# A change to a kernel

A Trainium2 kernel in raw Bass. Each change is traced through the code before it is run; then its result is given, and at the end why.

## The inputs

From the reference program:

~~~python
kernel_name = 'mk_flamingo_gated_d1_seqx_r4_ba3ac8'
~~~

The reference program's inputs, by name, type and shape:

~~~text
x: float32 [32, 128, 512]
ctx_2048: float32 [32, 128, 512]
g_xattn: float32 [1]
g_ffn: float32 [1]
L0_xattn_Wq: float32 [128, 128]
L0_xattn_bq: float32 [128]
L0_xattn_Wk: float32 [128, 128]
L0_xattn_bk: float32 [128]
L0_xattn_Wv: float32 [128, 128]
L0_xattn_bv: float32 [128]
L0_ffn_rms_weight: float32 [512]
L0_ffn_router_w: float32 [512, 8]
L0_ffn_w_gate: float32 [8, 512, 256]
L0_ffn_w_up: float32 [8, 512, 256]
L0_ffn_w_down: float32 [8, 256, 512]
L0_ffn_sw_gate: float32 [512, 256]
L0_ffn_sw_up: float32 [512, 256]
L0_ffn_sw_down: float32 [256, 512]
~~~

## The kernel

This version passes the check below. Parts that the changes do not touch are left out, as marked.

~~~python
import struct
from contextlib import ExitStack
import concourse.bass as bass
from concourse import mybir
F32 = mybir.dt.float32
BF16 = mybir.dt.bfloat16
F32R = mybir.dt.float32r
ALU = mybir.AluOpType
ACT = mybir.ActivationFunctionType
I32 = mybir.dt.int32
AX_X = mybir.AxisListType.X
P = 128
HEADS = 8
DH = P // HEADS
L = 512
KT = L // P
LN_EPS = 1e-5
RMS_EPS = 1e-6
DMA = 16
HI, MID, LO = range(3)
LOW = 1
STORED = ((LO, MID, HI), (HI, MID, LO))
FIRST = ((MID, HI, HI), (HI, HI, MID))
SECOND = ((LO, MID, HI), (HI, MID, LO))
def runs(parts):
    out = []
    for at, part in enumerate(parts):
        if out and part == out[-1][1] + out[-1][2]:
            out[-1][2] += 1
        else:
            out.append([at, part, 1])
    return out
def stored_runs(parts, n):
    return runs([STORED[n].index(part) for part in parts[n]])
READS = 2 * sum(len(stored_runs(parts, n)) for parts in (FIRST, SECOND) for n in range(2))
STACK = 3 * DH
LANE = P // 2
SHIFTED = LANE + STACK
STEPS = HEADS * KT
PROJECT_AT = {24: (3, 0), 28: (3, 1), 8: (2, 2)}
EVAC_AT = {25: (3, 0), 29: (3, 1), 9: (2, 2)}
HIGH_AT = (27, 31)
MAX_AT = (19, 3)
VALUES_LATE = 3
TURN_TOKENS_AT = 12
LOGITS_AT = 16
MOMENTS2_AT = 10
MOMENTS_AT = 27
RECIP_AT = 16
GROUP = 4
EXPERTS = 8
FF = 256
CHUNKS = L // P
IN_RING, OUT_RING = 5, 2
ARENA = 34112
W_ROWS = CHUNKS + FF // P
TWO_ONES = struct.unpack("f", struct.pack("I", 0x3F803F80))[0]
FIRST_BITS = 0x5F3759DF
X_AHEAD = 7
SLOTS = 4
IN_PLACE = SLOTS - 1
EARLY = 3
STAGE_AT = 15
LOADED = 2 * W_ROWS * DMA
CHUNK = 4
SPARES = 3
SPARE = SPARES * P
QUIET_AT = 20
SHARED_PARTS_AT = range(1, 19, 3)
FIRST_TOKENS_AT = 20
FIRST_JOB_AT = 24
EXP_SLOT = 26
COUNT_SLOT = 31
TAKEN = -3.0e38
class Arena:
    def __init__(self, tensor, start=0):
        self.tensor, self.at = tensor, start
    def take(self, words, dtype=F32):
        view = self.tensor[:, self.at:self.at + words]
        self.at += words
        return view if dtype == F32 else view.bitcast(dtype)
def build(nc, x_d, ctx_d, g_xattn_d, g_ffn_d, wq_d, bq_d, wk_d, bk_d, wv_d, bv_d, rms_d, router_d, w_d, out_d):
    B = x_d.shape[0]
    T = B * P
    NT = 2 * B + EXPERTS - 1
    es = ExitStack()
    with es:
        def sem(name):
            return es.enter_context(nc.semaphore(name))
        def sb(name, shape, dt=F32):
            return es.enter_context(nc.sbuf_tensor(name, shape, dt))
        def psum(name, shape, dt=F32):
            return es.enter_context(nc.psum_tensor(name, shape, dt))
        def dram(name, shape, dt):
            return nc.dram_tensor(name, shape, dt, kind="Internal").ap()
        xs = sb("xs", [P, B, L])
        with ExitStack() as tiles:
            tiles.enter_context(nc.sbuf_tensor("below_raw", [P, 2 * (SLOTS - 1), W_ROWS, L], F32))
            raw_expert = tiles.enter_context(nc.sbuf_tensor("raw_expert", [P, W_ROWS, L], F32))
            shared_hi = tiles.enter_context(nc.sbuf_tensor("shared_hi", [P, W_ROWS, L], F32R))
            tiles.enter_context(nc.sbuf_tensor("below_shared_lo", [P, ARENA - 2 * SLOTS * W_ROWS * L - W_ROWS * L], F32))
            shared_lo = tiles.enter_context(nc.sbuf_tensor("shared_lo", [P, W_ROWS, L], F32R))
        with ExitStack() as tiles:
            tiles.enter_context(nc.sbuf_tensor("below_early", [P, 2 * IN_PLACE - 2, W_ROWS, L], F32))
            early = [[tiles.enter_context(nc.sbuf_tensor(f"early_{part}{i}", [P, CHUNKS, P], F32R))
                      for part in ("hi", "lo")] for i in range(EARLY)]
            early_act_parts = [[tiles.enter_context(nc.sbuf_tensor(f"early_act_{part}{i}", [P, FF // P, P], F32R))
                                for part in ("hi", "lo")] for i in range(2)]
            early_act = [tiles.enter_context(nc.sbuf_tensor(f"early_act{i}", [P, FF], F32))[:] for i in range(2)]
        with ExitStack() as tiles:
            def under(name, shape, dt=F32R):
                return tiles.enter_context(nc.sbuf_tensor(name, shape, dt))
# ... lines 113 to 121 left out
        q_stack = [a.take(HEADS * L // 2, BF16).rearrange("p (h l) -> p h l", h=HEADS) for _ in range(3)]
        probs = [a.take(GROUP * L).rearrange("p (j l) -> p j l", j=GROUP) for _ in range(3)]
        k_stack = [a.take(HEADS * L // 2, BF16).rearrange("p (h l) -> p h l", h=HEADS) for _ in range(3)]
# ... lines 125 to 154 left out
        C = CHUNK * EXPERTS
        N_CHUNKS = B // CHUNK
        REGION = B * P
        MAP_TILES = EXPERTS * B + EXPERTS - 1
        def by_token(v):
            return v.rearrange("p (t e) -> p t e", e=EXPERTS)
        def by_expert(v):
            return v.rearrange("p (e t) -> p e t", e=EXPERTS)
# ... lines 163 to 169 left out
        mv = sb("mv", [P, B, 2])
        rstd = sb("rstd", [P, B])
        nmr = sb("nmr", [P, B])
        row_max = [sb(f"row_max{i}", [P, HEADS * KT]) for i in range(2)]
        m_rows = [sb(f"m_rows{i}", [GROUP * KT, 2, P], BF16) for i in range(2)]
        mv2 = sb("mv2", [P, B, 2])
        arg = sb("arg", [P, B])
        half_i = sb("half_i", [P, B], I32)
        r2 = sb("r2", [P, B])
        nmr2 = sb("nmr2", [P, B])
        newton = sb("newton", [P, 1])
        w_router = sb("w_router", [P, CHUNKS, EXPERTS])
        before = sb("before", [P, P], BF16)
        ones = sb("ones", [P, P], BF16)
        route = sb("route", [P, 12 * C])
        a = Arena(route)
        left, r_tmp, place, *pick = (a.take(C) for _ in range(5))
        rank, restart = a.take(C), a.take(C)
        counts = a.take(2 * C)
        top = a.take(8 * CHUNK).rearrange("p (n b) -> p n b", n=8)
        base, region, le_e = (a.take(EXPERTS) for _ in range(3))
# ... lines 191 to 212 left out
        M_PAIRS = 2
        turning = [banks[0], banks[1], banks[7]]
        LAST_TURNING = 2
        m_ps = [m_banks[:, 2 * i:2 * i + 2, :] for i in range(M_PAIRS)]
        pv_ps = banks[6]
        bank_of = {}
        parts_d = [[dram(f"parts_{n}{i}", (3, DH, HEADS, L), BF16) for i in range(2)] for n in "kq"]
        pv_d = dram("pv_d", (HEADS, 2 * DH, L), F32)
        rden_d = dram("rden_d", (HEADS, L), F32)
        h_d = dram("h_d", (T + SPARE, L), F32)
        ht_d = dram("ht_d", (B, P, L), F32)
        map_d = dram("map_d", (MAP_TILES * P, 2), F32)
        split_d = dram("split_d", (EXPERTS - IN_PLACE, 2, P, W_ROWS, L), F32)
        s_first = sem("s_first")
        s_const = sem("s_const")
        s_setup = sem("s_setup")
        s_ones = sem("s_ones")
        s_blank = [sem(f"s_blank{i}") for i in range(3)]
        s_x = [sem(f"s_xin{i}") for i in range(4)]
        s_ctx = [sem(f"s_ctx{i}") for i in range(2)]
        s_dve = sem("s_dve")
        s_rstd = sem("s_rstd")
        s_tanh = sem("s_tanh")
        s_gate = sem("s_gate")
# ... lines 237 to 241 left out
        s_part = sem("s_part")
        s_wr = [sem(f"s_wr{i}") for i in range(2)]
        s_rd = [sem(f"s_rd{i}") for i in range(3)]
        s_ms = sem("s_ms")
        s_mx = sem("s_mx")
# ... lines 247 to 306 left out
        G_PS = banks[4:6]
        Y_PS = banks[2:4]
        T_PS = banks[0:2]
        A_PS = banks[6]
        R_PS = banks[7]
        JOBS = B + NT
        def tokens_of(j):
            return early[j % EARLY] if j < B else h_parts[j % 2]
        def act_of(j):
            return early_act[j % 2] if j < B else routed_act[j % 2]
        def act_parts_of(j):
            return early_act_parts[j % 2] if j < B else act_parts[j % 2]
        def flat(v):
            return v[:].rearrange("p c n -> p (c n)")
        STAGED = [(e, r) for e in range(IN_PLACE, EXPERTS) for r in range(W_ROWS)]
        PLACED_JOBS = {0: range(7, 13), 13: range(20, 26), 26: range(B + 1, B + 7)}
        LOAD_AT = {j + r: (e, r) for e, j in enumerate(PLACED_JOBS) for r in range(W_ROWS)}
        SHARED_ROWS = {B - 5: (5,), B - 4: (4, 3), B - 3: (2, 1), B - 2: (0,)}
        PLACED_AT = {j: (e, r) for e, jobs in enumerate(PLACED_JOBS.values()) for r, j in enumerate(jobs)}
        CHOICES_AT = 10
        EXP_AT = 12
        COUNT_AT = 13
        PLACES_AT = 14
        TABLE_AT = 16
        MOMENTS_JOB = 6
        TURN_AT = 24
        n_const = 4
        TURNS = range(-3, B)
        ROUTER_JOBS = {0: B - 3, 4: B - 2, 9: B - 1}
        def is_b(b):
            return 0 <= b < B
        block = es.enter_context(nc.Block())
        def middle_rows(stack):
            return stack[LANE // 2:LANE, :, :].rearrange("p h l -> p (h l)").bitcast(F32)
        def lane(v, a):
            return v.rearrange("p (g a j) l -> p a g (j l)", g=2, a=2)[:, a, :, :]
        @block.sync
        def _(sp):
            def load(dst, src):
                sp.dma_start(dst, src).then_inc(s_const, DMA)
            def spare(rows):
                return rows.unsqueeze(1).broadcast_to([P, SPARES, L])
            def load_x(b):
                if b >= 4:
                    sp.wait_ge(s_rstd, b - 3)
                sp.dma_start(xs[:, b, :], x_d[b]).then_inc(s_x[b % 4], DMA)
            def load_ctx(b):
                if b >= 2:
                    sp.wait_ge(s_proj, 3 * (b - 2) + 3)
                sp.dma_start(ctx_in[b % 2], ctx_d[b]).then_inc(s_ctx[b % 2], DMA)
            def load_first(dst, src):
                sp.dma_start(dst, src).then_inc(s_first, DMA)
            load_ctx(0)
            load_first(wk[:], wk_d)
# ... lines 361 to 368 left out
            for b in range(1, X_AHEAD - 3):
                load_x(b)
            def write(b, n, part):
                if b >= 2 and part == HI:
                    sp.wait_ge(s_rd[(b - 2) % 3], READS * DMA * ((b - 2) // 3 + 1))
                if part == HI:
                    sp.wait_ge(s_hi, 2 * b + n + 1)
                else:
                    sp.wait_ge(s_part, 4 * b + 2 * n + part)
                sp.dma_start(parts_d[n][b % 2][STORED[n].index(part)].rearrange("d h l -> h d l"), parts[n][part]
                             ).then_inc(s_wr[n], DMA)
            def read(b, n):
                sp.wait_ge(s_wr[n], 3 * DMA * (b + 1))
                if b >= 3 and n == 0:
                    sp.wait_ge(s_es, STEPS * (b - 2))
                if b < 3 and n == 0:
                    sp.wait_ge(s_blank[b], 2)
                src = parts_d[n][b % 2]
                stack = (k_stack, q_stack)[n][b % 3]
                for a in range(2):
                    for row, parts_at in ((LANE * a, FIRST), (LANE * (1 - a), SECOND)):
                        for at, part, k in stored_runs(parts_at, n):
                            sp.dma_start(lane(stack[row + at * DH:row + (at + k) * DH, :, :], a),
                                         lane(src[part:part + k].rearrange("t d h l -> (t d) h l"), a)
                                         ).then_inc(s_rd[b % 3], DMA)
            def store_values(b):
                sp.wait_ge(s_u, 2 * b + 2)
                sp.wait_ge(s_fin, 2 * DMA * b)
                sp.dma_start(pv_d.rearrange("(g h) e l -> (h e) g l", g=2), pv_sb).then_inc(s_w, DMA)
            def load_denominators(b):
                sp.wait_ge(s_w, DMA * (b + 1))
                if b:
                    sp.wait_ge(s_rc, b)
                sp.dma_start(den_c, pv_d[:, DH, :].rearrange("h (c w) -> h c w", c=DH)).then_inc(s_sc, DMA)
            def store_reciprocals(b):
                sp.wait_ge(s_rc, b + 1)
                sp.dma_start(rden_d, rden_c).then_inc(s_r, DMA)
            def load_values(b):
                sp.wait_ge(s_r, DMA * (b + 1))
                if b:
                    sp.wait_ge(s_x2, b)
                sp.dma_start(pv_rden, rden_d.unsqueeze(1).broadcast_to([HEADS, DH, L])).then_inc(s_fin, DMA)
                sp.dma_start(pv_num, pv_d[:, 0:DH, :]).then_inc(s_fin, DMA)
            def store_tokens(b):
                sp.wait_ge(s_h, b + 1)
                sp.dma_start(h_d[b * P:(b + 1) * P, :], tok).then_inc(s_hst, DMA)
                if b == 0:
                    sp.dma_start(h_d[T:T + SPARE, :].rearrange("(k p) l -> p k l", p=P), spare(tok)).then_inc(s_hst, DMA)
            def store_turned(b):
                sp.wait_ge(s_hf, b + 1)
                sp.dma_start(ht_d[b], tok_t).then_inc(s_hts, DMA)
            def load_staged(k):
                e, r = STAGED[k]
                if k:
                    sp.wait_ge(s_sl, k)
                sp.dma_start(staged_raw, w_d[1 + e, :, r, :]).then_inc(s_raw, DMA)
            def store_staged(k):
                e, r = STAGED[k]
                for part, done in enumerate((s_sh, s_sl)):
                    sp.wait_ge(done, k + 1)
                    sp.dma_start(split_d[e - IN_PLACE, part, :, r, :], staged[part][:].bitcast(F32)).then_inc(s_sst, DMA)
            def source(j):
                sp.wait_ge(s_hts, DMA * (j + 1))
                if j >= 2:
                    sp.wait_ge(s_hr, j - 1)
                sp.dma_start(h_t[j % 2], ht_d[j].rearrange("p n -> p n")).then_inc(s_src[j % 2], DMA)
            def row(b, half):
                sp.wait_ge(s_mr, 2 * b + half + 1)
                for n in range(2):
                    sp.dma_start(q_stack[b % 3][STACK + n:STACK + n + 1, half * GROUP:(half + 1) * GROUP, :],
                                    m_rows[half][:, n, :]).then_inc(s_row[half], DMA)
            for i in TURNS:
                if is_b(i + 2):
                    write(i + 2, 1, HI)
                if is_b(i):
                    row(i, 1)
                if is_b(i - 1):
                    store_values(i - 1)
                if is_b(i + 2):
                    read(i + 2, 0)
                    write(i + 2, 1, MID)
                    write(i + 2, 1, LO)
                if is_b(i - 1):
                    load_denominators(i - 1)
                if is_b(i + 4) and i + 4 >= 2:
                    load_ctx(i + 4)
                if is_b(i - 3):
                    store_turned(i - 3)
                if is_b(i - 1):
                    store_reciprocals(i - 1)
                if is_b(i + 2):
                    read(i + 2, 1)
                if is_b(i + 1):
                    row(i + 1, 0)
                if is_b(i - 1):
                    load_values(i - 1)
# ... lines 465 to 472 left out
                if is_b(i + 3):
                    for part in (HI, MID, LO):
                        write(i + 3, 0, part)
                for r in SHARED_ROWS.get(i, ()):
                    if r == 2:
# ... lines 478 to 490 left out
            def load_expert(e, r):
                if e and r == 0:
                    sp.wait_ge(s_wrt, W_ROWS * e)
                sp.dma_start(raw_expert[:, r, :], w_d[1 + e, :, r, :]).then_inc(s_praw, DMA)
            def replace_expert(e):
                if e == IN_PLACE:
                    sp.wait_ge(s_wrt, W_ROWS * IN_PLACE)
                    sp.wait_ge(s_eid, 1)
                    sp.wait_ge(s_sst, 2 * DMA * len(STAGED))
                else:
                    sp.wait_ge(s_wrt, W_ROWS * IN_PLACE + LOADED * (e - IN_PLACE))
                    last = sp.value_load(slot_end[0:1, e - SLOTS:e - SLOTS + 1], min_val=B, max_val=JOBS)
                    sp.wait_ge(s_dn, last)
                landed = W_ROWS * IN_PLACE + LOADED * (e - IN_PLACE)
                for r in range(W_ROWS):
                    if r:
                        sp.wait_ge(s_wrt, landed + 2 * DMA * r)
                    for part in range(2):
                        sp.dma_start(w_ring[:, e % SLOTS, part, r, :].bitcast(F32), split_d[e - IN_PLACE, part, :, r, :]
                                     ).then_inc(s_wrt, DMA)
            for j in range(B + 3):
# ... lines 512 to 542 left out
        def _(pool):
            links = [0]
            def link(ins):
                links[0] += 1
                ins.then_inc(s_pool, 1)
                pool.wait_ge(s_pool, links[0])
            link(nc.gpsimd.memset(ident[:], 0.0))
            nc.gpsimd.affine_select(out=ident[:], in_=ident[:], compare_op=ALU.not_equal, fill=1.0, base=0,
                                    pattern=[[-1, P]], channel_multiplier=1).then_inc(s_setup, 1)
            def refine(r, b):
                for _ in range(3):
                    link(nc.gpsimd.tensor_scalar(newton[:], r, r, arg[:, b:b + 1], ALU.mult, ALU.mult))
                    link(nc.gpsimd.tensor_scalar(newton[:], newton[:], -0.5, 1.5, ALU.mult, ALU.add))
                    link(nc.gpsimd.tensor_tensor(r, r, newton[:], ALU.mult))
            def normalise(b):
                pool.wait_ge(s_rstd, b + 1)
                refine(rstd[:, b:b + 1], b)
                link(nc.gpsimd.tensor_scalar(nmr[:, b:b + 1], mv[:, b, 0:1], rstd[:, b:b + 1], -1.0,
                                             ALU.mult, ALU.mult))
                if b >= 2:
                    pool.wait_ge(s_proj, 3 * (b - 2) + 2)
                nc.gpsimd.tensor_scalar(xn[b % 2], xs[:, b, :], rstd[:, b:b + 1], nmr[:, b:b + 1],
                                        ALU.mult, ALU.add).then_inc(s_xn, 1)
            def split(b, n):
                pool.wait_ge(s_hi, 2 * b + n + 1)
                pool.wait_ge(s_part, 4 * b + 2 * n)
                pool.wait_ge(s_wr[n], 3 * DMA * b)
                hi, mid, lo = parts[n]
                nc.gpsimd.tensor_tensor(mid, proj[n], hi, ALU.subtract).then_inc(s_part, 1)
                link(nc.gpsimd.tensor_tensor(rest, proj[n], hi, ALU.subtract))
                pool.wait_ge(s_part, 4 * b + 2 * n + 1)
                nc.gpsimd.tensor_tensor(lo, rest, mid, ALU.subtract).then_inc(s_part, 1)
                pool.wait_ge(s_part, 4 * b + 2 * n + 2)
            def add_attention(b):
                pool.wait_ge(s_fin, 2 * DMA * (b + 1))
                if b == 0:
                    pool.wait_ge(s_gate, 1)
                link(nc.gpsimd.tensor_tensor(pv_num, pv_num, pv_rden, ALU.mult))
                link(nc.gpsimd.tensor_scalar(pv_num, pv_num, tgates[:, 0:1], tg_bv[:], ALU.mult, ALU.add))
                nc.gpsimd.tensor_tensor(xs[:, b, :], xs[:, b, :], pv_num, ALU.add).then_inc(s_x2, 1)
                pool.wait_ge(s_x2, b + 1)
            link(nc.gpsimd.memset(before[:], 0.0))
# ... lines 585 to 596 left out
            def tokens(b):
                pool.wait_ge(s_guess, b + 1)
                r = r2[:, b:b + 1]
                refine(r, b)
                link(nc.gpsimd.tensor_scalar(nmr2[:, b:b + 1], mv2[:, b, 0:1], r, -1.0, ALU.mult, ALU.mult))
                if b:
                    pool.wait_ge(s_tr, b)
                    pool.wait_ge(s_hst, DMA * (b + 1))
                else:
                    pool.wait_ge(s_wnorm, 2 * DMA)
                link(nc.gpsimd.tensor_scalar(tok, xs[:, b, :], r, nmr2[:, b:b + 1], ALU.mult, ALU.add))
                nc.gpsimd.tensor_tensor(tok, tok, w_rms, ALU.mult).then_inc(s_h, 1)
                pool.wait_ge(s_h, b + 1)
            def staged_low(k):
                pool.wait_ge(s_sh, k + 1)
                if k:
                    pool.wait_ge(s_sst, 2 * DMA * k)
                nc.gpsimd.tensor_tensor(staged[LOW][:], staged_raw, staged[HI][:].bitcast(F32), ALU.subtract
                                        ).then_inc(s_sl, 1)
            def scatter(b):
                if b == 0:
                    pool.wait_ge(s_map0, 3 * DMA)
                pool.wait_ge(s_slot, b // CHUNK + 1)
                for k in range(2):
                    nc.gpsimd.indirect_dma_start(
                        map_d, bass.IndirectOffsetOnAxis(ap=slots[:, k, b:b + 1], axis=0),
                        meta[:, k, b, :], None).then_inc(s_sc2, DMA)
            pool.wait_ge(s_iota, 7)
            for n in (1, 2):
                nc.gpsimd.memset(middle_rows(q_stack[n]), 0.0).then_inc(s_blank[n], 1)
                pool.wait_ge(s_blank[n], 1)
            normalise(0)
            for n in (1, 2):
                link(nc.gpsimd.memset(v_ones[n][:, :, :, DH:], 1.0))
                nc.gpsimd.memset(middle_rows(k_stack[n]), TWO_ONES).then_inc(s_blank[n], 1)
                pool.wait_ge(s_blank[n], 2)
            for i in TURNS:
                if is_b(i + 2) and i + 2 > 0:
# ... lines 635 to 660 left out
            def gather(i):
                if i >= IN_RING:
                    pool.wait_ge(s_tr, B + i - IN_RING + 1)
                nc.gpsimd.indirect_dma_start(gathered[i % IN_RING], None, h_d,
                                             bass.IndirectOffsetOnAxis(ap=ids[:, i:i + 1], axis=0)
                                             ).then_inc(s_got[i % IN_RING], DMA)
            def add_to_output(i):
                if i > OUT_RING:
                    added = pool.value_load(added_of[0:1, i:i + 1], min_val=DMA, max_val=DMA * NT)
                pool.wait_ge(s_yrt, i + 1)
                if 1 <= i <= OUT_RING:
                    pool.wait_ge(s_acc[i - 1], DMA)
                elif i:
                    pool.wait_ge(s_acc[(i - 1) % OUT_RING], added)
                nc.gpsimd.indirect_dma_start(out_d, bass.IndirectOffsetOnAxis(ap=ids[:, i:i + 1], axis=0),
                                             y_sb[i % OUT_RING], None, compute_op=ALU.add
                                             ).then_inc(s_acc[i % OUT_RING], DMA)
# ... lines 678 to 680 left out
            first = min(B, IN_RING + OUT_RING)
            pool.wait_ge(s_res[0], (first + 1) * DMA)
            for i in range(IN_RING):
                gather(i)
            pool.wait_ge(s_res[1], (B - first) * DMA)
            for i in range(NT):
                if i and i - 1 + IN_RING < NT:
# ... lines 688 to 690 left out
        def _(pe):
            taken = [0]
            last_reader = [None] * len(turning)
            def take_bank(user, reader, count, at=None):
                if at is None:
                    at = taken[0] % len(turning)
                    taken[0] += 1
                if last_reader[at]:
                    pe.wait_ge(*last_reader[at])
                last_reader[at] = (reader, count)
                bank_of[user] = turning[at]
                return turning[at]
# ... lines 703 to 720 left out
            def max_scores(b, u):
# ... lines 722 to 724 left out
                if u == 0:
                    pe.wait_ge(s_rd[b % 3], READS * DMA * (b // 3 + 1))
                pair = n // 2
                if pair >= M_PAIRS:
                    pe.wait_ge(s_mx, pair - M_PAIRS + 1)
                for a in range(2):
                    rows, h = slice(LANE * a, LANE * a + STACK), GROUP * g + 2 * a + j
                    nc.tensor.matmul(m_ps[pair % M_PAIRS][:, a, :], q_stack[b % 3][rows, h, qt * P:(qt + 1) * P],
                                     k_stack[b % 3][rows, h, :], start=True, stop=True).then_inc(s_ms, 1)
            def turn_maxima(b, half):
                n = GROUP * KT
                if b == 0 and half == 0:
                    pe.wait_ge(s_setup, 1)
                pe.wait_ge(s_mx, (STEPS * b + n * (half + 1)) // 2)
                out = take_bank(("maxima", b, half), s_mr, 2 * b + half + 1)
                nc.tensor.transpose(out[0:n, 0:P], row_max[b % 2][:, n * half:n * (half + 1)],
                                    ident[:]).then_inc(s_mt, 1)
            def exp_scores(b, s):
                g, kt, j = s // (GROUP * KT), s // GROUP % KT, s % GROUP
                h = GROUP * g + j
                n = STEPS * b + s
                if kt == 0 and j == 0:
                    pe.wait_ge(s_row[g], 2 * DMA * (b + 1))
                if n == 0:
                    pe.wait_ge(s_ones, 1)
                out = take_bank(("scores", b, s), s_exp, n + 1)
                nc.tensor.matmul(out, k_stack[b % 3][0:SHIFTED, h, kt * P:(kt + 1) * P],
                                 q_stack[b % 3][0:SHIFTED, h, :], start=True, stop=True).then_inc(s_es, 1)
            def transpose_tile(out, src):
                for c in range(CHUNKS):
                    last = nc.tensor.transpose(out[:, c * P:(c + 1) * P], src[:, c * P:(c + 1) * P], ident[:])
                last.then_inc(s_tr, 1)
            def turn_tokens(b, at=None):
                out = take_bank(("tokens", b), s_hf, b + 1, at)
                pe.wait_ge(s_h, b + 1)
                transpose_tile(out, tok)
            def router_logits(b, at=None):
                out = take_bank(("logits", b), s_lc, b + 1, at)
                for c in range(CHUNKS):
                    last = nc.tensor.matmul(out[:, 0:EXPERTS], tok_t[:, c, :], w_router[:, c, :],
                                            start=(c == 0), stop=(c == CHUNKS - 1))
                last.then_inc(s_lg, 1)
            def values(b, r):
                g, kt = divmod(r, KT)
                pair = 8 * b + r
                pe.wait_ge(s_exp, STEPS * b + GROUP * (r + 1))
                if r == 0:
                    pe.wait_ge(s_evac, 3 * b + 3)
                if kt == 0 and pair:
                    pe.wait_ge(s_u, pair // KT)
                for j in range(GROUP):
                    last = nc.tensor.matmul(pv_ps[2 * DH * j:2 * DH * (j + 1), :], v_ones[b % 3][:, kt, GROUP * g + j, :],
                                            probs[pair % 3][:, j, :], start=(kt == 0), stop=(kt == KT - 1))
                last.then_inc(s_pv, 1)
            def count_choices(c, at=None):
                out = take_bank(("counts", c), s_cc, c + 1, at)
                pe.wait_ge(s_ch, c + 1)
                if c == 0:
                    pe.wait_ge(s_setup, 3)
                nc.tensor.matmul(out[:, 0:C], before[:], chosen[:], start=True, stop=True)
                nc.tensor.matmul(out[:, C:2 * C], ones[:], chosen[:], start=True, stop=True).then_inc(s_cnt, 1)
            def turn_map():
                pe.wait_ge(s_map, DMA)
                for n in range(2):
                    last = nc.tensor.transpose(R_PS[:, n * P:n * P + NT], slot_map[0:NT, :, n], ident[0:NT, 0:NT])
                last.then_inc(s_mtr, 1)
            def tokens(i):
                pe.wait_ge(s_got[i % IN_RING], DMA * (i // IN_RING + 1))
                pe.wait_ge(s_hr, B + i - 1)
                transpose_tile(T_PS[i % 2], gathered[i % IN_RING])
            expert = {}
            def load_expert_of(j):
                if j == B:
                    pe.wait_ge(s_eid, 1)
                at = slice(j - B, j - B + 1)
                expert[j] = (pe.value_load(slot_of[0:1, at], min_val=0, max_val=SLOTS - 1),
                             pe.value_load(need_of[0:1, at], min_val=W_ROWS,
                                           max_val=W_ROWS * IN_PLACE + LOADED * (EXPERTS - IN_PLACE)))
            def routed_weights(j, part, row):
                return w_ring[:, bass.ds(expert[j][0], 1), part, row, :].rearrange("p e n -> p (e n)")
            def weights(j, part, row):
                return (shared_hi, shared_lo)[part][:, row, :] if j < B else routed_weights(j, part, row)
            def three_products(out, parts, j, first_row, chunks):
                hi, lo = parts
                for c in range(chunks):
                    for n, (v, part) in enumerate(((hi, 0), (hi, 1), (lo, 0))):
                        last = nc.tensor.matmul(out, v[:, c, :], weights(j, part, first_row + c),
                                                start=(c == 0 and n == 0), stop=(c == chunks - 1 and n == 2))
                return last
            def gate_up(j):
                pe.wait_ge(s_hr, j + 1)
                if j == 0:
                    pe.wait_ge(s_wsp, W_ROWS)
                    pe.wait_ge(s_mx, STEPS // 2 * B)
                if j >= B:
                    pe.wait_ge(s_wrt, expert[j][1])
                if j >= 2:
                    pe.wait_ge(s_a, j - 1)
                three_products(G_PS[j % 2], tokens_of(j), j, 0, CHUNKS).then_inc(s_gu, 1)
            def turn_act(j):
                pe.wait_ge(s_a, j + 1)
                if j:
                    pe.wait_ge(s_al, j)
                else:
                    pe.wait_ge(s_u, 2 * B)
                for f in range(FF // P):
                    last = nc.tensor.transpose(A_PS[:, f * P:(f + 1) * P], act_of(j)[:, f * P:(f + 1) * P], ident[:])
                last.then_inc(s_ta, 1)
            def down(j):
                pe.wait_ge(s_al, j + 1)
                if j == 0:
                    pe.wait_ge(s_exp, STEPS * B)
                if j >= 2:
                    if j - 2 < B:
                        pe.wait_ge(s_ysh, j - 1)
                    else:
                        pe.wait_ge(s_yrt, j - 1 - B)
                three_products(Y_PS[j % 2], act_parts_of(j), j, CHUNKS, FF // P).then_inc(s_dn, 1)
# ... lines 843 to 892 left out
        def _(dve):
            links = [0]
            def link(ins):
                links[0] += 1
                ins.then_inc(s_dve, 1)
                dve.wait_ge(s_dve, links[0])
            def chain(*ops):
                for n, op in enumerate(ops):
                    if n:
                        dve.wait_ge(s_dve, done)
                        yield
                    ins = op()
                    if n < len(ops) - 1:
                        links[0] += 1
                        done = links[0]
                        ins.then_inc(s_dve, 1)
            def run(steps):
                for _ in steps:
                    pass
            def advance(steps, n):
                for _ in range(n):
                    next(steps)
            def first_value(r, b):
                half = half_i[:, b:b + 1]
                return (lambda: nc.vector.tensor_single_scalar(half, arg[:, b:b + 1].bitcast(I32), 1,
                                                               ALU.arith_shift_right),
                        lambda: nc.vector.tensor_scalar(r.bitcast(I32), half, -1.0, float(FIRST_BITS),
                                                        ALU.mult, ALU.add))
            def moments(b):
                dve.wait_ge(s_x[b % 4], DMA * (b // 4 + 1))
                shift, first = first_value(rstd[:, b:b + 1], b)
                return chain(lambda: nc.vector.bn_stats(stats[:, b, :], xs[:, b, :]),
                             lambda: nc.vector.bn_aggr(mv[:, b, :], stats[:, b, :]),
                             lambda: nc.vector.tensor_scalar_add(arg[:, b:b + 1], mv[:, b, 1:2], LN_EPS),
                             shift, lambda: first().then_inc(s_rstd, 1))
            def moments2(b):
                dve.wait_ge(s_x2, b + 1)
                shift, first = first_value(r2[:, b:b + 1], b)
                return chain(lambda: nc.vector.bn_stats(stats[:, b, :], xs[:, b, :]),
                             lambda: nc.vector.bn_aggr(mv2[:, b, :], stats[:, b, :]),
                             lambda: nc.vector.tensor_scalar(arg[:, b:b + 1], mv2[:, b, 1:2], 1.0 + RMS_EPS,
                                                             LN_EPS * RMS_EPS, ALU.mult, ALU.add),
                             shift, lambda: first().then_inc(s_guess, 1))
            def split_first(n):
                dve.wait_ge(s_hi, n + 1)
                if n:
                    dve.wait_ge(s_part, 2)
                hi, mid, lo = parts[n]
                nc.vector.tensor_tensor(mid, proj[n], hi, ALU.subtract).then_inc(s_part, 1)
                link(nc.vector.tensor_tensor(rest, proj[n], hi, ALU.subtract))
                dve.wait_ge(s_part, 2 * n + 1)
                nc.vector.tensor_tensor(lo, rest, mid, ALU.subtract).then_inc(s_part, 1)
            def take_logits(b):
                dve.wait_ge(s_lg, b + 1)
                if b == 0:
                    dve.wait_ge(s_map0, 3 * DMA)
                nc.vector.tensor_copy(logits[:, b * EXPERTS:(b + 1) * EXPERTS], bank_of["logits", b][:, 0:EXPERTS]
                                      ).then_inc(s_lc, 1)
            def invert(b):
                dve.wait_ge(s_sc, DMA * (b + 1))
                if b:
                    dve.wait_ge(s_r, DMA * b)
                nc.vector.reciprocal(rden_c, den_c).then_inc(s_rc, 1)
            def maximum(b, u):
                dve.wait_ge(s_ms, STEPS * b + u + 2)
                if u == 0 and b >= 2:
                    dve.wait_ge(s_mt, 2 * (b - 2) + 2)
                half, w = divmod(u // 2, GROUP * KT // 2)
                pair = row_max[b % 2][:, GROUP * KT * half:GROUP * KT * (half + 1)].rearrange("p (a w) -> p w a", a=2)[:, w, :]
                nc.vector.reduce_max(pair, m_ps[(STEPS * b + u) // 2 % M_PAIRS], AX_X).then_inc(s_mx, 1)
            def maxima_rows(b, half):
                n = GROUP * KT
                turned = bank_of["maxima", b, half][0:n, 0:P]
                dve.wait_ge(s_mt, 2 * b + half + 1)
                if b:
                    dve.wait_ge(s_row[half], 2 * DMA * b)
                return chain(
                    lambda: nc.vector.tensor_scalar(m_rows[half][:, 0, :], turned, -1.0, None, ALU.mult),
                    lambda: nc.vector.scalar_tensor_tensor(m_rows[half][:, 1, :], turned, -1.0,
                                                           m_rows[half][:, 0, :], ALU.mult, ALU.subtract
                                                           ).then_inc(s_mr, 1))
            nc.vector.memset(middle_rows(q_stack[0]), 0.0).then_inc(s_blank[0], 1)
            nc.vector.memset(middle_rows(k_stack[0]), TWO_ONES).then_inc(s_blank[0], 1)
            nc.vector.memset(v_ones[0][:, :, :, DH:], 1.0).then_inc(s_ones, 1)
            run(moments(0))
            split_first(0)
            split_first(1)
            run(moments(1))
            dve.wait_ge(s_tanh, 1)
            dve.wait_ge(s_first, 4 * DMA)
            nc.vector.tensor_tensor(tg_bv[:], tgates[:, 0:1], bias[:, 2:3], ALU.mult).then_inc(s_gate, 1)
            dve.wait_ge(s_iota, 7)
            for v in (rank, region, tile_p, tile_no[:]):
                link(nc.vector.tensor_copy(v, v.bitcast(I32)))
            link(nc.vector.tensor_copy(base, region))
            for k in range(2):
                link(nc.vector.tensor_copy(meta[:, k, :, 0], slots[:, 0, :]))
# ... lines 990 to 997 left out
            TT = nc.vector.tensor_tensor
            def each(v):
                return v.unsqueeze(2).broadcast_to([P, CHUNK, EXPERTS])
            def choose(k, p):
                return (lambda: nc.vector.reduce_max(top[:, k, :], by_token(p), AX_X),
                        lambda: TT(by_token(r_tmp), by_token(p), each(top[:, k, :]), ALU.is_equal),
                        lambda: TT(r_tmp, r_tmp, rank, ALU.mult),
                        lambda: nc.vector.reduce_max(top[:, 2, :], by_token(r_tmp), AX_X),
                        lambda: TT(by_token(pick[k]), by_token(rank), each(top[:, 2, :]), ALU.is_equal))
            def choices(c):
                own = logits[:, C * c:C * (c + 1)]
                dve.wait_ge(s_lc, CHUNK * (c + 1))
                return chain(
                    *choose(0, own),
                    lambda: nc.vector.scalar_tensor_tensor(left, pick[0], TAKEN, own, ALU.mult, ALU.add),
                    *choose(1, left),
                    lambda: TT(top[:, 3, :], top[:, 1, :], top[:, 0, :], ALU.subtract),
                    lambda: TT(by_expert(chosen[:]).rearrange("p e t -> p t e"), by_token(pick[0]), by_token(pick[1]),
                               ALU.add).then_inc(s_ch, 1))
            def take_counts(c):
                dve.wait_ge(s_cnt, c + 1)
                nc.vector.tensor_copy(counts, bank_of["counts", c][:, 0:2 * C]).then_inc(s_cc, 1)
            def places(c):
                behind, totals = counts[:, 0:C], counts[:, C:2 * C]
                at = slice(CHUNK * c, CHUNK * (c + 1))
                first = by_expert(totals)[:, :, 0]
                placed = by_expert(place).rearrange("p e t -> p t e")
                dve.wait_ge(s_cc, c + 1)
                dve.wait_ge(s_ex, c + 1)
                return chain(
                    lambda: nc.vector.tensor_scalar_add(top[:, 5, :], top[:, 4, :], 1.0),
                    lambda: nc.vector.reciprocal(meta[:, 0, at, 1], top[:, 5, :]),
                    lambda: TT(meta[:, 1, at, 1], top[:, 4, :], meta[:, 0, at, 1], ALU.mult),
                    lambda: TT(first, first, base, ALU.add),
                    lambda: nc.vector.tensor_tensor_scan(place, restart, totals, 0.0, ALU.mult, ALU.add),
                    lambda: nc.vector.tensor_copy(base, by_expert(place)[:, :, CHUNK - 1]),
                    lambda: TT(place, place, behind, ALU.add),
# ... lines 1035 to 1040 left out
            def shared_parts(r):
                dve.wait_ge(s_wsh, W_ROWS * DMA)
                if r == 0:
                    dve.wait_ge(s_part, 4 * B)
                return chain(
                    lambda: nc.vector.tensor_copy(shared_hi[:, r, :], w_shared[:, r, :]),
                    lambda: nc.vector.tensor_tensor(shared_lo[:, r, :], w_shared[:, r, :],
                                                    shared_hi[:, r, :].bitcast(F32), ALU.subtract).then_inc(s_wsp, 1))
            def first_tokens():
                hi, lo = (flat(v) for v in tokens_of(0))
                dve.wait_ge(s_src[0], DMA)
                dve.wait_ge(s_es, STEPS * (B - 1))
                return chain(lambda: nc.vector.tensor_copy(hi, h_t[0]),
                             lambda: nc.vector.tensor_tensor(lo, h_t[0], hi.bitcast(F32), ALU.subtract
                                                             ).then_inc(s_hr, 1))
# ... lines 1056 to 1087 left out
            def tile_table():
# ... lines 1089 to 1100 left out
                link(nc.vector.reduce_sum(top[:, 0, 0:1], le_e, AX_X))
                TT(map_of, top[:, 0, 0:1], tile_p, ALU.add).then_inc(s_map_of, 1)
                yield
                le_v = le.rearrange("p (n e) -> p n e", e=EXPERTS)
# ... lines 1105 to 1118 left out
                link(nc.vector.tensor_scalar(slot_end, per_e[:, 1, :], float(B), None, ALU.add))
                TT(slot_of, tile_no[:], le[:, 0:NT], ALU.add).then_inc(s_eid, 1)
            def placed_low(e, r):
                dve.wait_ge(s_ph, W_ROWS * e + r + 1)
                nc.vector.tensor_tensor(w_ring[:, e, LOW, r, :], raw_expert[:, r, :], w_ring[:, e, HI, r, :].bitcast(F32),
                                        ALU.subtract).then_inc(s_wrt, 1)
            def tokens_low(j):
                hi, lo = (flat(v) for v in tokens_of(j))
                dve.wait_ge(s_hh, j)
                whole = h_t[j % 2] if j < B else T_PS[j % 2]
                nc.vector.tensor_tensor(lo, whole, hi.bitcast(F32), ALU.subtract).then_inc(s_hr, 1)
            def act_low(j):
                hi, lo = (flat(v) for v in act_parts_of(j))
                dve.wait_ge(s_at, j + 1)
                nc.vector.tensor_tensor(lo, A_PS[:, 0:FF], hi.bitcast(F32), ALU.subtract).then_inc(s_al, 1)
            def times_up(j):
                dve.wait_ge(s_si, j + 1)
                if j >= 2:
                    dve.wait_ge(s_ta, j - 1)
                nc.vector.tensor_tensor(act_of(j), hidden[j % 2], G_PS[j % 2][:, FF:2 * FF], ALU.mult).then_inc(s_a, 1)
            def add_shared(j):
                dve.wait_ge(s_dn, j + 1)
                nc.vector.scalar_tensor_tensor(xs[:, j, :], Y_PS[j % 2], tgates[:, 1:2], xs[:, j, :],
                                               ALU.mult, ALU.add).then_inc(s_ysh, 1)
            for j in range(JOBS + 1):
                if j == 2:
# ... lines 1145 to 1184 left out
        def _(act_e):
            def evacuate(b, n):
# ... lines 1187 to 1189 left out
                if n < 2:
                    if b:
                        act_e.wait_ge(s_part, 4 * (b - 1) + 2 * n + 2)
                        act_e.wait_ge(s_wr[n], 3 * DMA * b)
                    nc.scalar.activation(proj[n], bank_of["projection", b, n], ACT.Identity, bias=bias[:, n:n + 1]).then_inc(s_evac, 1)
                    return
                if b >= 3:
                    act_e.wait_ge(s_pv, 8 * (b - 2))
                nc.scalar.copy(v_ones[b % 3][:, :, :, 0:DH],
                               bank_of["projection", b, n].rearrange("p (t h d) -> p t h d", t=KT, h=HEADS)).then_inc(s_evac, 1)
            def high_part(b, n):
                act_e.wait_ge(s_evac, 3 * b + n + 1)
                nc.scalar.copy(parts[n][HI], proj[n]).then_inc(s_hi, 1)
            def exponential(b, s):
                n = STEPS * b + s
                act_e.wait_ge(s_es, n + 1)
                group, j = divmod(n, GROUP)
                if j == 0 and group >= 3:
                    act_e.wait_ge(s_pv, group - 2)
                nc.scalar.activation(probs[group % 3][:, j, :], bank_of["scores", b, s], ACT.Exp,
                                     scale=float(DH) ** -0.5).then_inc(s_exp, 1)
            def take_values(b, g):
                act_e.wait_ge(s_pv, 8 * b + 4 * g + 4)
                if b:
                    act_e.wait_ge(s_w, DMA * b)
                nc.scalar.copy(pv_sb[:, g, :], pv_ps).then_inc(s_u, 1)
            def take_turned(b):
                act_e.wait_ge(s_tr, b + 1)
                if b:
                    act_e.wait_ge(s_lg, b)
                    act_e.wait_ge(s_hts, DMA * b)
                nc.scalar.copy(tok_t.rearrange("p c n -> p (c n)"), bank_of["tokens", b]).then_inc(s_hf, 1)
            def staged_high(k):
                act_e.wait_ge(s_raw, DMA * (k + 1))
                if k:
                    act_e.wait_ge(s_sl, k)
                    act_e.wait_ge(s_sst, 2 * DMA * k)
                nc.scalar.copy(staged[HI][:], staged_raw).then_inc(s_sh, 1)
            def exponentials(c):
                act_e.wait_ge(s_ch, c + 1)
                nc.scalar.activation(top[:, 4, :], top[:, 3, :], ACT.Exp).then_inc(s_ex, 1)
            for i in TURNS:
                if i == -2:
                    act_e.wait_ge(s_const, n_const * DMA)
                    nc.scalar.activation(tgates[:], gates[:], ACT.Tanh).then_inc(s_tanh, 1)
                for s in range(STEPS):
                    if is_b(i):
                        exponential(i, s)
                    if s in HIGH_AT and is_b(i + 3):
                        high_part(i + 3, HIGH_AT.index(s))
                    if s == EXP_SLOT and i >= 7 and (i - 7) % CHUNK == 0:
                        exponentials((i - 7) // CHUNK)
                    if s == STAGE_AT and 0 <= i + 2 < len(STAGED):
# ... lines 1243 to 1252 left out
            def placed_high(e, r):
                if r == 0:
                    act_e.wait_ge(s_praw, DMA * W_ROWS * (e + 1))
                if e == IN_PLACE - 1:
                    act_e.wait_ge(s_dn, B)
                nc.scalar.copy(w_ring[:, e, HI, r, :], raw_expert[:, r, :]).then_inc(s_ph, 1)
            def silu(j):
                act_e.wait_ge(s_gu, j + 1)
                if j >= 2:
                    act_e.wait_ge(s_a, j - 1)
                nc.scalar.activation(hidden[j % 2], G_PS[j % 2][:, 0:FF], ACT.Silu).then_inc(s_si, 1)
            def weigh(i):
                j = B + i
                act_e.wait_ge(s_dn, j + 1)
                if i == 0:
                    act_e.wait_ge(s_ids, 1)
                if i == 0:
                    act_e.wait_ge(s_res[0], (min(B, IN_RING + OUT_RING) + 1) * DMA)
                if i >= OUT_RING:
                    act_e.wait_ge(s_acc[i % OUT_RING], DMA * (i // OUT_RING))
                nc.scalar.activation(y_sb[i % OUT_RING], Y_PS[j % 2], ACT.Copy, scale=wts[:, i:i + 1]).then_inc(s_yrt, 1)
            def take_act(j):
                act_e.wait_ge(s_ta, j + 1)
                if j >= 2:
                    act_e.wait_ge(s_dn, j - 1)
                nc.scalar.copy(flat(act_parts_of(j)[HI]), A_PS[:, 0:FF]).then_inc(s_at, 1)
            def take_tokens(j):
                if j < B:
                    act_e.wait_ge(s_src[j % 2], DMA * (j // 2 + 1))
                    whole = h_t[j % 2]
                    if j >= EARLY:
                        act_e.wait_ge(s_gu, j - EARLY + 1)
                else:
                    act_e.wait_ge(s_tr, j + 1)
                    whole = T_PS[j % 2]
                    if j >= B + 2:
                        act_e.wait_ge(s_gu, j - 1)
                nc.scalar.copy(flat(tokens_of(j)[HI]), whole).then_inc(s_hh, 1)
# ... lines 1291 to 1305 left out
def kernel(**inputs):
# ... lines 1307 to 1309 left out
    def attention(name):
        return inputs["L0_xattn_" + name]
    def ffn(name):
        return inputs["L0_ffn_" + name]
# ... lines 1314 to 1327 left out
    tensors = [nc.dram_tensor(name, value.shape, mybir.dt.from_np(value.dtype), kind="ExternalInput").ap()
               for name, value in arrays.items()]
    tensors.append(nc.dram_tensor("out", (tokens + SPARE, L), F32, kind="ExternalOutput").ap())
# ... lines 1331 to 1334 left out
~~~

## The check

Each version is built for the chip and then run in the instruction-level simulator with its race detector on. The run must end, and the outputs must be finite and agree with the reference within bounds. A version can fail by a data race, a semaphore race, a deadlock, NaN or inf, wrong values, a read of memory that it has not written, or a refusal by the build. The simulator fills memory that was never written with NaN and refuses most reads of bytes that still belong to an earlier tile.

## Change 1, to the kernel above

~~~diff
--- before.py
+++ after.py
@@ -178,6 +178,7 @@
         r2 = sb("r2", [P, B])
         nmr2 = sb("nmr2", [P, B])
         newton = sb("newton", [P, 1])
+        first_newton = sb("first_newton", [P, 1])
         w_router = sb("w_router", [P, CHUNKS, EXPERTS])
         before = sb("before", [P, P], BF16)
         ones = sb("ones", [P, P], BF16)
@@ -224,6 +225,7 @@
         map_d = dram("map_d", (MAP_TILES * P, 2), F32)
         split_d = dram("split_d", (EXPERTS - IN_PLACE, 2, P, W_ROWS, L), F32)
         s_first = sem("s_first")
+        s_first_r = sem("s_first_r")
         s_const = sem("s_const")
         s_setup = sem("s_setup")
         s_ones = sem("s_ones")
@@ -340,6 +342,13 @@
             return stack[LANE // 2:LANE, :, :].rearrange("p h l -> p (h l)").bitcast(F32)
         def lane(v, a):
             return v.rearrange("p (g a j) l -> p a g (j l)", g=2, a=2)[:, a, :, :]
+        def stack_pieces(b, n, a):
+            src = parts_d[n][b % 2]
+            stack = (k_stack, q_stack)[n][b % 3]
+            return [(lane(stack[row + at * DH:row + (at + k) * DH, :, :], a),
+                     lane(src[part:part + k].rearrange("t d h l -> (t d) h l"), a))
+                    for row, parts_at in ((LANE * a, FIRST), (LANE * (1 - a), SECOND))
+                    for at, part, k in stored_runs(parts_at, n)]
         @block.sync
         def _(sp):
             def load(dst, src):
@@ -381,16 +390,13 @@
                 sp.wait_ge(s_wr[n], 3 * DMA * (b + 1))
                 if b >= 3 and n == 0:
                     sp.wait_ge(s_es, STEPS * (b - 2))
-                if b < 3 and n == 0:
+                if 0 < b < 3 and n == 0:
                     sp.wait_ge(s_blank[b], 2)
-                src = parts_d[n][b % 2]
-                stack = (k_stack, q_stack)[n][b % 3]
-                for a in range(2):
-                    for row, parts_at in ((LANE * a, FIRST), (LANE * (1 - a), SECOND)):
-                        for at, part, k in stored_runs(parts_at, n):
-                            sp.dma_start(lane(stack[row + at * DH:row + (at + k) * DH, :, :], a),
-                                         lane(src[part:part + k].rearrange("t d h l -> (t d) h l"), a)
-                                         ).then_inc(s_rd[b % 3], DMA)
+                if b == 0 and n == 1:
+                    sp.wait_ge(s_blank[0], 2)
+                for a in range(1 if b == 0 else 2):
+                    for dst, src in stack_pieces(b, n, a):
+                        sp.dma_start(dst, src).then_inc(s_rd[b % 3], DMA)
             def store_values(b):
                 sp.wait_ge(s_u, 2 * b + 2)
                 sp.wait_ge(s_fin, 2 * DMA * b)
@@ -444,7 +450,7 @@
                     row(i, 1)
                 if is_b(i - 1):
                     store_values(i - 1)
-                if is_b(i + 2):
+                if is_b(i + 2) and i + 2 > 0:
                     read(i + 2, 0)
                     write(i + 2, 1, MID)
                     write(i + 2, 1, LO)
@@ -556,7 +562,8 @@
                     link(nc.gpsimd.tensor_tensor(r, r, newton[:], ALU.mult))
             def normalise(b):
                 pool.wait_ge(s_rstd, b + 1)
-                refine(rstd[:, b:b + 1], b)
+                if b:
+                    refine(rstd[:, b:b + 1], b)
                 link(nc.gpsimd.tensor_scalar(nmr[:, b:b + 1], mv[:, b, 0:1], rstd[:, b:b + 1], -1.0,
                                              ALU.mult, ALU.mult))
                 if b >= 2:
@@ -924,7 +931,7 @@
                 return chain(lambda: nc.vector.bn_stats(stats[:, b, :], xs[:, b, :]),
                              lambda: nc.vector.bn_aggr(mv[:, b, :], stats[:, b, :]),
                              lambda: nc.vector.tensor_scalar_add(arg[:, b:b + 1], mv[:, b, 1:2], LN_EPS),
-                             shift, lambda: first().then_inc(s_rstd, 1))
+                             shift, lambda: first().then_inc(s_rstd if b else s_first_r, 1))
             def moments2(b):
                 dve.wait_ge(s_x2, b + 1)
                 shift, first = first_value(r2[:, b:b + 1], b)
@@ -975,9 +982,15 @@
             nc.vector.memset(middle_rows(k_stack[0]), TWO_ONES).then_inc(s_blank[0], 1)
             nc.vector.memset(v_ones[0][:, :, :, DH:], 1.0).then_inc(s_ones, 1)
             run(moments(0))
+            r = rstd[:, 0:1]
+            for n in range(3):
+                dve.wait_ge(s_first_r, n + 1)
+                link(nc.vector.tensor_scalar(first_newton[:], r, r, arg[:, 0:1], ALU.mult, ALU.mult))
+                link(nc.vector.tensor_scalar(first_newton[:], first_newton[:], -0.5, 1.5, ALU.mult, ALU.add))
+                nc.vector.tensor_tensor(r, r, first_newton[:], ALU.mult).then_inc(s_rstd if n == 2 else s_first_r, 1)
             split_first(0)
+            run(moments(1))
             split_first(1)
-            run(moments(1))
             dve.wait_ge(s_tanh, 1)
             dve.wait_ge(s_first, 4 * DMA)
             nc.vector.tensor_tensor(tg_bv[:], tgates[:, 0:1], bias[:, 2:3], ALU.mult).then_inc(s_gate, 1)
@@ -1230,6 +1243,12 @@
                 nc.scalar.activation(top[:, 4, :], top[:, 3, :], ACT.Exp).then_inc(s_ex, 1)
             for i in TURNS:
                 if i == -2:
+                    act_e.wait_ge(s_blank[0], 2)
+                    for n in range(2):
+                        act_e.wait_ge(s_wr[n], 3 * DMA)
+                        for a in range(n, 2):
+                            for dst, src in stack_pieces(0, n, a):
+                                nc.scalar.dma_start(dst, src).then_inc(s_rd[0], DMA)
                     act_e.wait_ge(s_const, n_const * DMA)
                     nc.scalar.activation(tgates[:], gates[:], ACT.Tanh).then_inc(s_tanh, 1)
                 for s in range(STEPS):
~~~

### Trace

1. The diff, hunk by hunk.
   - `first_newton` is a new [P, 1] fp32 SBUF tensor.
   - `s_first_r` is a new semaphore.
   - `stack_pieces(b, n, a)` returns destination and source pairs over k_stack/q_stack[b % 3] and parts_d[n][b % 2].
   - `read` loses its own loop. The `s_blank` wait for b = 0 moves to n == 1, and b = 0 covers only a = 0.
   - The turn loop's guard becomes `if is_b(i + 2) and i + 2 > 0:` over `read(i + 2, 0)`, `write(i + 2, 1, MID)` and `write(i + 2, 1, LO)`.
   - `normalise` skips `refine` for b = 0.
   - `moments(0)` ends by incrementing s_first_r in place of s_rstd.
   - The DVE prologue gains three Newton steps, and `run(moments(1))` moves before `split_first(1)`.
   - ACT at i == -2 gains waits on s_blank[0] and s_wr[n], plus DMAs that increment s_rd[0].

2. New SBUF tensor and semaphore. `first_newton` takes 4 bytes per partition before any padding, and the total cannot be formed from the printed lines. Its first access is the write by the first `tensor_scalar`, so no unwritten bytes are read. All operands of the new instructions are fp32 in SBUF with [P, 1] pointer scalars, which VectorE accepts.

3. Do the Newton steps on DVE order their reads after their writes? The Trainium skill states that VectorE's drain does not make a same-engine read-after-write safe, so each link needs a wait.
   - `first().then_inc(s_first_r, 1)` brings s_first_r to 1. Trip n = 0 waits for 1.
   - Both `tensor_scalar` calls go through `link`, which increments s_dve and waits.
   - The multiply writes r and increments s_first_r to 2. Trip 1 waits for 2 and its multiply gives 3. Trip 2 waits for 3 and its multiply increments s_rstd to 1.
   - The rewrite of first_newton in trips 1 and 2 comes after the wait for the multiply that read it.
   - arg[:, 0:1] was finished inside the chain before `shift` ran.

   Each link has its wait.

4. Does Pool see the refined value? `normalise(0)` does `pool.wait_ge(s_rstd, 1)`, and s_rstd reaches 1 only through the trip-2 multiply, unless moments(1) gets there first. moments(1) runs after split_first(0) on the same queue, and split_first(0) waits for `s_hi` at 1. That needs proj, hence xn, hence s_rstd at 1. So the first count belongs to b = 0. For b = 1, `moments(1)` gives 2, which normalise(1) awaits. This closes.

5. Does moving moments(1) before split_first(1) upset anything? moments(1) waits for s_x[1] at 16. The printed prologue loads x for b = 1, 2, 3 with `range(1, X_AHEAD - 3)`, none of which wait, since `load_x` waits only for b >= 4. split_first(1) still waits for s_hi at 2 and s_part at 2. Its `rest` is reused only after split_first(0)'s lo has raised s_part to 2. No cycle arises here.

6. Count of the reads for b = 0. STORED[0] = (LO, MID, HI), so FIRST[0] gives indices 1, 2, 2: two runs. SECOND[0] gives 0, 1, 2: one run. For n = 1, FIRST[1] gives 0, 0, 1: two runs, and SECOND[1] gives one. READS = 2 * (2 + 1 + 2 + 1) = 12.
   After the change, ACT issues `range(0, 2)` for n = 0, six pieces, and `range(1, 2)` for n = 1, three pieces. SP issues a = 0 of n = 1, three pieces. That is 12 pieces, or 192 on s_rd[0], which matches PE's `READS * DMA` for b = 0. The number is right, provided every DMA is issued.

7. Blank rows: ACT waits for s_blank[0] at 2, and SP's q read does as well. DVE raises both with its first two memsets. Both DMA queues therefore follow the memsets of the middle rows.

8. Now the guard in the turn loop, with its three statements. In the version before, at i = -2 (b = 0) the block ran `read(0, 0)`, `write(0, 1, MID)` and `write(0, 1, LO)`. With the new guard i + 2 = 0 fails, and all three are skipped. `read(0, 0)` has its replacement in ACT's DMAs. Do the two writes have one?
   - Printed calls to `write`: `write(i + 2, 1, HI)` at the top of the loop, the guarded MID and LO, and `write(i + 3, 0, part)` for k.
   - For n = 1 and b = 0 only HI remains.
   - The ACT hunk adds DMAs out of parts_d and none into it. Nothing in the diff adds an increment of s_wr[1].
   - Lines 361 to 368 stand before `def write`. Lines 465 to 472 are left out and unchanged, and the earlier version had exactly three q writes per b in the printed calls, matching `3 * DMA * (b + 1)`.

   So parts_d[1][0] never gets its MID and LO rows in turn 0.

9. Semaphore values on SP. At i = -3: the three k writes of b = 0 bring s_wr[0] to 48. At i = -2: `write(0, 1, HI)` waits for s_hi at 2, which high_part(0, 1) gives at s = 31 of ACT's turn -3, and brings s_wr[1] to 16. The guarded block is skipped. `load_ctx(2)` waits for s_proj at 3, which the b = 0 projections can give. Then `read(0, 1)` executes `sp.wait_ge(s_wr[1], 3 * DMA * 1)`, that is 48. The value is 16. The next n = 1 writes are at i = -1, later on this same queue, behind the wait.

10. Could another engine supply the missing 32? ACT at i == -2 issues six k pieces once s_wr[0] is 48, then does `act_e.wait_ge(s_wr[1], 3 * DMA)` with n = 1 and meets the same value 16. Pool's `split(1, 1)` would wait for `s_wr[1]` at 48 too. PE's `max_scores(0, 0)` wants s_rd[0] at 192 and gets at most 96, from ACT's six k pieces. No queue goes on to an increment of s_wr[1].

11. Remaining check: does anything fail before that stop? ACT's k pieces read parts_d[0][0] after s_wr[0] at 48, the full count of three DMAs; the Trainium skill says only the full count means that the data has landed. They write k_stack[0] beside nothing else at that time, since PE has not yet passed its s_rd[0] wait. No unordered access shows in the printed lines.

12. Weighing. The Newton chain, the reordered moments, the piece count and the blank waits all close. The guard `i + 2 > 0` also removed two writes that its replacement does not issue, so s_wr[1] stays at 16 while SP and ACT both ask for 48. This happens on every schedule, and no earlier fault was found. The forecast is that the run stops for ever in turn -2.

Verdict before the run: it deadlocks (chance of passing: 4 in 100).

### Result

The version deadlocked.

~~~text
DeadlockException: Deadlock detected!
simulate(): machine quiescent with 50 timeline(s) still parked — deadlock:
  core 0 I-21875: parked on SemWait { wait: SyncWait { sync_type: semaphore, id: 116, ant_name: Some("s_tanh"), wait_mode: sem_ge_imm, wait_value: Some(1), wait_reg: None }, receive_overhead_ns: 11 }
  core 0 I-2360: parked on SemWait { wait: SyncWait { sync_type: semaphore, id: 115, ant_name: Some("s_rstd"), wait_mode: sem_ge_imm, wait_value: Some(3), wait_reg: None }, receive_overhead_ns: 35 }
  core 0 I-25413: parked on SemWait { wait: SyncWait { sync_type: semaphore, id: 125, ant_name: Some("s_wr1"), wait_mode: sem_ge_imm, wait_value: Some(48), wait_reg: None }, receive_overhead_ns: 4 }
[cut]
~~~

## Trying a fix

Steps 8 to 10 found it: the message's `s_wr1` wait for 48 is the q count left at 16. The `s_tanh` wait for 1 is DVE's, behind ACT's stop; the `s_rstd` wait for 3 likely follows from DVE's stop. The rest is cut.

~~~diff
--- before.py
+++ after.py
@@ -451,6 +451,7 @@
                 if is_b(i - 1):
                     store_values(i - 1)
-                if is_b(i + 2) and i + 2 > 0:
-                    read(i + 2, 0)
+                if is_b(i + 2):
+                    if i + 2 > 0:
+                        read(i + 2, 0)
                     write(i + 2, 1, MID)
                     write(i + 2, 1, LO)
~~~

The two writes bring `s_wr[1]` to 48 before `read(0, 1)`, and `split_first(1)` feeds them without needing ACT's turn -2. SP no longer waits for `s_wr[0]` at 48, but `write(1, 0, HI)` waits for `s_hi` at 3, which ACT raises after its own wait, so later increments stay ordered. `s_rd[0]` gets 192. The left-out lines and a fault hidden behind the stop remain the risk; a pass is likely. Chance of passing: 88 in 100.

The patched version passed the check.

The passing run confirms that the two `write` calls for b = 0 were what was missing; the patched version was not run on a chip. The patch cures the fault: the guard now covers `read` alone. It gives up nothing of the change, since ACT keeps its nine pieces. ACT could also issue both writes, behind their `s_part` waits and ahead of its own `s_wr[1]` wait; no run tried that. No run tested the Newton chain or the moved `moments(1)` alone, so neither is proven by itself.

## Why change 1 failed

The deciding rule is from the code: a wait needs enough increments to be issued, and those must not stand behind the wait, on its own queue or by way of another. Before the change the block, guarded by `is_b(i + 2)` alone, issued both writes for every b, ahead of `read(i + 2, 1)`. A chip would hang as well, since the missing DMAs are absent from the program; not run.

The trace in hindsight. Steps 8 to 10 decided it. Two slips. Step 8, "in turn 0": the writes are lost at i = -2, as its own opening says; 0 is the batch.

Step 4, "That needs proj, hence xn, hence s_rstd at 1", rests on projection code that is not printed and is likely false: s_hi at 1 is the k part (`parts_d` is built over "kq"), and `s_proj, 3 * (b - 2) + 2` releases xn only after the second projection. The conclusion stands without it: the trip-2 multiply precedes moments(1) on the same in-order DVE queue.

The run of the patched version had no complaint about the Newton chain, the moved moments(1) or ACT's reads.

To carry over. When a guard is put round a block so that one call in it can move to another engine, check every other statement in the block and recount each semaphore that a skipped statement raised.
